# A change to a kernel

A Trainium2 kernel in raw Bass. Each change is traced through the code before it is run; then its result is given, and at the end why.

## The inputs

The reference program's inputs, by name, type and shape:

~~~text
x: float32 [4, 256, 128]
ctx_512: float32 [4, 1601, 64]
L0_attn_Wq: float32 [128, 256]
L0_attn_Wk: float32 [128, 256]
L0_attn_Wv: float32 [128, 256]
L0_attn_Wo: float32 [256, 128]
L0_xattn_Wk: float32 [128, 128]
L0_xattn_bk: float32 [128]
L0_xattn_Wq: float32 [128, 128]
L0_xattn_bq: float32 [128]
L0_xattn_Wv: float32 [128, 128]
L0_xattn_bv: float32 [128]
L0_xattn_Wck: float32 [64, 128]
L0_xattn_bck: float32 [128]
L0_xattn_Wcq: float32 [128, 128]
L0_xattn_bcq: float32 [128]
L0_xattn_Wcv: float32 [64, 128]
L0_xattn_bcv: float32 [128]
L0_xattn_Wp: float32 [128, 128]
L0_xattn_bp: float32 [128]
L0_ffn_gate_W: float32 [8, 128]
L0_ffn_W_gate: float32 [8, 512, 128]
L0_ffn_W_up: float32 [8, 512, 128]
L0_ffn_W_down: float32 [8, 128, 512]
L1_attn_w_qkv: float32 [3072, 128]
L1_attn_w_fproj: float32 [64, 32]
L1_attn_b_fproj: float32 [64]
L1_attn_w_out: float32 [128, 1024]
L1_attn_b_out: float32 [128]
L1_xattn_ln1_g: float32 [128]
L1_xattn_ln1_b: float32 [128]
L1_xattn_ln2_g: float32 [128]
L1_xattn_ln2_b: float32 [128]
L1_xattn_a1_wq: float32 [16, 128, 32]
L1_xattn_a1_wk: float32 [16, 128, 32]
L1_xattn_a1_wv: float32 [16, 128, 32]
L1_xattn_a1_li1_w: float32 [512, 128]
L1_xattn_a1_li1_b: float32 [128]
L1_xattn_a1_lnx_g: float32 [128]
L1_xattn_a1_lnx_b: float32 [128]
L1_xattn_a1_lny_g: float32 [128]
L1_xattn_a1_lny_b: float32 [128]
L1_xattn_a1_ln3_g: float32 [128]
L1_xattn_a1_ln3_b: float32 [128]
L1_xattn_a1_li2_w: float32 [128, 512]
L1_xattn_a1_li2_b: float32 [512]
L1_xattn_a1_li3_w: float32 [512, 128]
L1_xattn_a1_li3_b: float32 [128]
L1_xattn_a2_wq: float32 [16, 128, 32]
L1_xattn_a2_wk: float32 [16, 64, 32]
L1_xattn_a2_wv: float32 [16, 64, 32]
L1_xattn_a2_li1_w: float32 [512, 128]
L1_xattn_a2_li1_b: float32 [128]
L1_xattn_a2_lnx_g: float32 [128]
L1_xattn_a2_lnx_b: float32 [128]
L1_xattn_a2_lny_g: float32 [64]
L1_xattn_a2_lny_b: float32 [64]
L1_xattn_a2_ln3_g: float32 [128]
L1_xattn_a2_ln3_b: float32 [128]
L1_xattn_a2_li2_w: float32 [128, 512]
L1_xattn_a2_li2_b: float32 [512]
L1_xattn_a2_li3_w: float32 [512, 128]
L1_xattn_a2_li3_b: float32 [128]
L1_ffn_centroids: float32 [8, 128]
L1_ffn_ln_g: float32 [8, 128]
L1_ffn_ln_b: float32 [8, 128]
L1_ffn_w1: float32 [8, 512, 128]
L1_ffn_b1: float32 [8, 512]
L1_ffn_w2: float32 [8, 128, 512]
L1_ffn_b2: float32 [8, 128]
~~~

## The kernel

This version passes the check below. Parts that the changes do not touch are left out, as marked.

~~~python
from contextlib import ExitStack
import numpy as np
import concourse.bass as bass
from concourse import mybir
F32 = mybir.dt.float32
BF16 = mybir.dt.bfloat16
ALU = mybir.AluOpType
ACT = mybir.ActivationFunctionType
AX = mybir.AxisListType
P = 128
B = 4
N = 256
C = 128
CC = 64
T_CTX = 1601
KT_CTX = -(-T_CTX // P)
TAIL = T_CTX - (KT_CTX - 1) * P
NT = B * N // P
H = 16
BH = B * H
E = 8
F = 512
# ... lines 23 to 28 stand in the diff
SINK_EPS = 0.05
Q_PART = {1: (0, 0, 0, 1, 1, 2), 2: (0, 0, 1, 1, 0, 2)}
K_PART = {1: (0, 1, 2, 0, 1, 0), 2: (0, 1, 0, 1, 2, 0)}
class Sem:
    def __init__(self, ctx, nc, name):
        self.s = ctx.enter_context(nc.semaphore(name))
        self.base = CREDIT
    def at(self, n):
        return n + self.base
    def passed(self, n):
        self.base += n
class K:
    def __init__(self):
        self.sems = {}
def columns(widths):
    at, n = {}, 0
    for name, w in widths:
        at[name] = (n, w)
# ... lines 47 to 64 left out
def sub(tensor, table, name, rows=P):
    a, w = table[name]
    return tensor[0:rows, a:a + w]
# ... lines 68 to 72 left out
def stage_setup(nc, k, ctx, d):
    def sb(name, shape, dt=F32):
        return ctx.enter_context(nc.sbuf_tensor(name, shape, dt))
# ... lines 76 to 83 left out
    k.ones = sb("ones", [P, P])
    k.spread = sb("spread", [P, P])
    k.col = sb("col", [P, COL_N])
    k.row = sb("row", [P, ROW_N])
    k.eps = sb("eps", [P, 1])
    k.ln_st = sb("ln_st", [P, NT, 6])
# ... lines 90 to 96 stand in the diff
                 "values0", "values1", "divided", "inverted", "out"):
        k.sems[name] = Sem(ctx, nc, name)
    sems = k.sems
    with nc.Block() as block:
        @block.sync
        def _(sp):
            for s in sems.values():
                sp.sem_inc(s.s, CREDIT)
            sp.dma_start(k.col[:, :], d["col"]).then_inc(sems["loaded"].s, 16)
            sp.dma_start(k.row[:, :], d["row"].broadcast_to([P, ROW_N])).then_inc(sems["loaded"].s, 16)
            sp.dma_start(k.x[:, :, :], d["x"].rearrange("(t p) c -> p t c", p=P)).then_inc(sems["loaded"].s, 16)
    with nc.Block() as block:
        @block.sync
        def _(sp):
            sp.wait_ge(sems["loaded"].s, sems["loaded"].at(48))
        @block.gpsimd
        def _(g):
            f = sems["filled"]
# ... lines 115 to 136 left out
    sems["loaded"].passed(48)
    sems["filled"].passed(16)
def stage_norm(nc, k, src, dst, gain=None, shift=None):
    vec, act = k.sems["vec"], k.sems["act"]
    nv = [0]
    with nc.Block() as block:
        @block.vector
        def _(v):
# ... lines 145 to 152 left out
            for t in range(NT):
                ins = v.tensor_scalar(dst[:, t, :], src[:, t, :], k.ln_mv[:, t, 0:1], k.ln_rs[:, t:t + 1],
# ... lines 155 to 157 left out
            if gain is not None:
# ... lines 159 to 161 left out
                v.tensor_tensor(dst[:, :, :], dst[:, :, :], g3, ALU.mult).then_inc(vec.s, 1)
                v.wait_ge(vec.s, vec.at(4))
                v.tensor_tensor(dst[:, :, :], dst[:, :, :], b3, ALU.add).then_inc(vec.s, 1)
# ... lines 165 to 174 left out
def stage_transpose(nc, k, src, outs):
    mm, read = k.sems["mm"], k.sems["read"]
    with nc.Block() as block:
# ... lines 178 to 184 left out
        def _(v):
            for half in range(2):
                v.wait_ge(mm.s, mm.at(half + 1))
                for dst, gain, shift in outs:
                    o = dst[:, half * 512:(half + 1) * 512]
                    if gain is None:
                        v.tensor_copy(o, k.ps[:, half, :]).then_inc(read.s, 1)
                    else:
                        v.tensor_scalar(o, k.ps[:, half, :], gain, shift, ALU.mult, ALU.add).then_inc(read.s, 1)
    mm.passed(2)
    read.passed(2 * len(outs))
def stage_load(nc, k, moves):
    loaded = k.sems["loaded"]
    with nc.Block() as block:
        @block.sync
        def _(sp):
            for dst, src in moves:
                sp.dma_start(dst, src).then_inc(loaded.s, 16)
            sp.wait_ge(loaded.s, loaded.at(16 * len(moves)))
    loaded.passed(16 * len(moves))
class Scratch:
    def __init__(self, nc, name, D, T, which, exact=False, thin=False):
        self.D, self.T = D, T
        self.exact = exact
        self.passes = 1 if exact or 6 * D <= P else 2
        self.spp = 1 if exact else 6 // self.passes
        self.R = D * self.spp
        self.thin = thin
        shape = (3, BH * D, T) if thin else (self.passes, BH * D, self.spp, T)
        self.ap = nc.dram_tensor(name, shape, F32 if exact else BF16, kind="Internal").ap()
        part = (Q_PART if which == "q" else K_PART)[self.passes]
        self.part = part
        self.moves = []
        for n, p in enumerate(part if not thin else ()):
            ps, sl = divmod(n, self.spp) if not exact else (0, 0)
            if self.moves and self.moves[-1][0] == ps:
                mp, ms, mn, m0, rep = self.moves[-1]
                if p == m0 and (mn == 1 or rep):
                    self.moves[-1] = (mp, ms, mn + 1, m0, True)
                    continue
                if p == m0 + mn and not rep:
                    self.moves[-1] = (mp, ms, mn + 1, m0, False)
                    continue
            self.moves.append((ps, sl, 1, p, False))
        self.stores = 1 if thin else len(self.moves)
        self.loads = 6 if thin else self.passes
    def store(self, sp, sem, row0, tile, col0, width):
        if self.thin:
            sp.dma_start(self.ap[:, bass.ds(row0, P), col0:col0 + width].rearrange("a r t -> r a t"),
                         tile[:, :, :]).then_inc(sem.s, 16)
            return
# ... lines 236 to 241 stand in the diff
            for n, part in enumerate(self.part):
                ps, slot = divmod(n, self.spp)
                sp.dma_start(dst[slot * D:(slot + 1) * D, ps, :, :],
                             self.ap[part][bass.ds(s * (G * D), G * D), :].rearrange(
                                 "(g d) t -> d g t", g=G)).then_inc(sem.s, 16)
            return
        for ps in range(self.passes):
            v = self.ap[ps].rearrange("r s t -> (r s) t")[bass.ds(s * (G * R), G * R), :]
            sp.dma_start(dst[0:R, ps, :, :], v.rearrange("(g r) t -> r g t", g=G)).then_inc(sem.s, 16)
class Values:
    def __init__(self, nc, name, D, T):
        self.D, self.T = D, T
        self.DP = max(D, 32)
        self.G = P // self.DP
        self.NB = H // self.G
        self.ap = nc.dram_tensor(name, (B * self.NB, T, P), F32, kind="Internal").ap()
    def store(self, sp, sem, b, t0, n, tile):
        sp.dma_start(self.ap[bass.ds(b * self.NB, self.NB), t0:t0 + n, :].rearrange("k t c -> t k c"),
                     tile[0:n, :].rearrange("p (k c) -> p k c", c=P)).then_inc(sem.s, 16)
RING = 4
LAG = 2
def stage_project(nc, k, name, heads, values):
    mm, read, act, vec, pool = (k.sems[n] for n in ("mm", "read", "act", "vec", "pool"))
    wrote = [k.sems["wrote%d" % n] for n in range(RING)]
    vwrote = [k.sems["vwrote%d" % n] for n in range(RING)]
# ... lines 267 to 270 left out
    before = []
# ... lines 272 to 274 left out
    if values:
        vsrc, vw, vbias, vals = values
        D, DP = vals.D, vals.DP
    with ExitStack() as ctx:
# ... lines 279 to 288 left out
        with nc.Block() as block:
            @block.tensor
            def _(pe):
# ... lines 292 to 295 left out
                for t in range(NV):
                    pe.wait_ge(read.s, read.at(t - 3))
# ... lines 298 to 315 left out
            def _(v):
# ... lines 317 to 326 left out
                for t in range(NV):
# ... lines 328 to 331 left out
                    if vbias is None:
                        v.tensor_copy(o, i).then_inc(read.s, 1)
                    else:
                        v.tensor_tensor(o, i, vbias.rearrange("p (h d) -> p h d", d=D), ALU.add).then_inc(read.s, 1)
# ... lines 336 to 342 left out
            def _(sp):
# ... lines 344 to 348 left out
                for t in range(NV):
                    sp.wait_ge(read.s, read.at(t + 1))
# ... lines 351 to 358 left out
    read.passed(NV)
# ... lines 360 to 362 left out
def firsts(u):
    return 0 if u < 0 else u + 1 + max(0, u - LAG)
def seconds(u, total):
    return min(u + LAG + 1, total) + u + 1
def stage_attention(nc, k, name, T, scale, mask, qs, ks, vals, out):
    cross = T == T_CTX
# ... lines 369 to 377 stand in the diff
    NBUF = 4
# ... lines 379 to 384 stand in the diff
        slots = [(qt, g, 2, 0) for qt in range(2) for g in range(0, G, 2)]
    groups = [[kt] for kt in range(KT)] if G == 4 else [[0, 1]]
    NG = len(groups)
    folded = DP > vals.D
    if folded:
        slots.insert((len(slots) + 1) // NG - 1, None)
    NSL = len(slots)
    PIECES = 2 if NSL == 2 else 4
    (scores, scores_read, negmax, shift_t, shift_in, st_ready, exp_done, probs_used, out_read,
     masked, vec, filled, divided, inverted) = (k.sems[n] for n in (
         "scores", "scores_read", "negmax", "shift_t", "shift_in", "st_ready", "exp_done", "probs_used",
# ... lines 396 to 410 stand in the diff
        mxp = sb("mxp", [P, 2 * G, 4]) if cross else None
# ... lines 412 to 420 stand in the diff
                return g * P, P
            return g * N, 0
        def tile_rows(kt):
            return TAIL if cross and kt == KT - 1 else P
        with nc.Block() as block:
# ... lines 426 to 431 stand in the diff
                    v = vals.ap[bass.ds(s, 1), :, :].rearrange("s t c -> (s t) c")
                    n = (KT - 1) * P if cross else T
                    sp.dma_start(vs[:, vb, 0:n // P, :],
                                 v[0:n, :].rearrange("(k p) c -> p k c", p=P)).then_inc(arrived[vb].s, 16)
                    if cross:
                        sp.dma_start(vs[0:TAIL, vb, KT - 1, :], v[n:T, :]).then_inc(arrived[vb].s, 16)
                def load(s, buf, more=NBUF):
                    sp.wait_ge(probs_used.s, s * NG + probs_used.base)
                    if more > 2:
# ... lines 441 to 447 stand in the diff
                rounds(sp, NS - NBUF, NBUF, load)
                for r in range(NBUF):
                    load(NS - NBUF + r, r, more=NBUF - 1 - r)
            @block.tensor
            def _(pe):
                def score_slot(s, buf, j):
                    if j == 0:
                        pe.wait_ge(ops[buf].s, (s - buf) * (16 * NDMA // NBUF) + (16 * NDMA + ops[buf].base))
                    pe.wait_ge(scores_read.s, (s * NSL + (j - 1)) + scores_read.base)
                    if slots[j] is None:
                        spread_denominators(s, (buf + 1) % 2, buf * NSL + j)
                        return
                    qt, g0, ng, c = slots[j]
                    bank = k.ps[:, (buf * NSL + j) % 2, :]
                    n = CW if cross else (P if mask == "causal" and qt == 0 else N)
# ... lines 463 to 468 stand in the diff
                        if mask == "causal":
                            ins = pe.matmul(o[:, n - P:n], k.identb[:, :], k.mask_qk[:, :],
                                            start=False, stop=True, skip_group_check=True)
                    ins.then_inc(scores.s, 1)
                def shift_rows(s, buf):
# ... lines 474 to 481 stand in the diff
                def transposed_scores(s, buf, grp):
                    ring = (buf * NG + grp) % 2
                    if grp == 0:
                        pe.wait_ge(shift_in.s, (s + 1) + shift_in.base)
                    pe.wait_ge(exp_done.s, (s * NG + (grp - 1)) + exp_done.base)
                    banks = k.ps[:, 2 + 2 * ring:4 + 2 * ring, :].rearrange("p a b -> p (a b)")
                    for kt in groups[grp]:
                        rows = tile_rows(kt)
# ... lines 490 to 495 stand in the diff
                                                qb[0:r, buf, p, g, q0:N], start=(p == 0), stop=(p == passes - 1))
                            if mask == "causal":
                                ins = pe.matmul(o[:, 0:P], k.identb[:, :], k.mask_kq[:, :],
                                                start=False, stop=True, skip_group_check=True)
                    ins.then_inc(st_ready.s, 1)
                def weigh(s, buf, grp, between=()):
                    ring = (buf * NG + grp) % 2
                    pe.wait_ge(exp_done.s, (s * NG + (grp + 1)) + exp_done.base)
# ... lines 504 to 507 left out
                    if mask == "after":
                        pe.wait_ge(masked.s, (s * NG + (grp + 1)) + masked.base)
                    for kt in groups[grp]:
                        rows = tile_rows(kt)
                        last = kt == KT - 1
                        for ones in (False,) if folded else (False, True):
                            for g in range(G):
                                c, q0 = st_columns(g, kt)
                                w = k.ones[0:rows, 0:DP] if ones else vs[0:rows, buf % 2, kt, g * DP:(g + 1) * DP]
                                o = k.ps[g * DP:(g + 1) * DP, 6, (N if ones else 0):(2 * N if ones else N)]
                                pr = prob[0:rows, ring, c:c + N - q0]
                                if ones or mask != "after":
                                    ins = pe.matmul(o[:, q0:N], w, pr, start=(kt == 0 and not ones), stop=last,
                                                    skip_group_check=True)
                                    continue
                                ins = pe.matmul(o[:, kt * P:(kt + 1) * P], w, pm[:, ring, kt, g, :], start=(kt == 0),
                                                stop=last, skip_group_check=True)
                                if kt == 1:
                                    ins = pe.matmul(o[:, 0:P], w, pr[:, 0:P], start=False, stop=last,
                                                    skip_group_check=True)
                            if kt == groups[grp][-1] and not ones:
                                for j in between:
                                    score_slot(s + 2, (buf + 2) % NBUF, j)
# ... lines 531 to 535 left out
                def last_denominators(s):
                    index = NS * NSL + (s - (NS - 2))
                    pe.wait_ge(scores_read.s, index - 1 + scores_read.base)
                    spread_denominators(s + 2, (s - 1) % 2, index)
                def step(s, buf, more=NBUF):
                    for grp in range(NG):
                        here = range(grp * NSL // NG, (grp + 1) * NSL // NG) if more > 1 else ()
                        n = len(here)
                        a_, b_ = (n, n) if NG == 1 else (max(0, n - 2), max(0, n - 1)) if cross else ((n + 1) // 2,) * 2
                        ahead, middle, beside = here[0:a_], here[a_:b_], here[b_:]
                        if NG == 1 and more > 0:
                            shift_rows(s + 1, buf + 1)
                        for j in ahead:
                            score_slot(s + 2, (buf + 2) % NBUF, j)
                        if grp < NG - 1:
                            transposed_scores(s, buf, grp + 1)
                        elif more > 0:
                            transposed_scores(s + 1, (buf + 1) % NBUF, 0)
                        for j in middle:
                            score_slot(s + 2, (buf + 2) % NBUF, j)
                        if NG > 1 and grp == 0 and more > 0:
                            shift_rows(s + 1, buf + 1)
                        weigh(s, buf, grp, beside)
# ... lines 559 to 564 stand in the diff
                shift_rows(0, 0)
                transposed_scores(0, 0, 0)
                rounds(pe, NS - NBUF, NBUF, step)
                for r in range(NBUF):
                    step(NS - NBUF + r, r, more=NBUF - 1 - r)
                if folded:
                    last_denominators(NS)
            @block.vector
            def _(v):
                def maxima(s, buf, between=None):
                    v.wait_ge(negmax.s, (s - 1) + negmax.base)
                    held = 0
                    for j, slot in enumerate(slots):
                        v.wait_ge(scores.s, (s * NSL + (j + 1)) + scores.base)
                        bank = k.ps[:, (buf * NSL + j) % 2, :]
                        if slot is None:
# ... lines 581 to 583 left out
                            continue
                        qt, g0, ng, c = slot
                        if cross:
                            i, o = bank[:, 0:CW], mxp[:, qt * G + g0, c:c + 1]
                        else:
                            n = P if mask == "causal" and qt == 0 else N
                            i = bank[:, 0:ng * n].rearrange("p (g n) -> p g n", g=ng)
                            o = mx[:, buf % 2, qt * G + g0:qt * G + g0 + ng]
                        v.tensor_reduce(o, i, AX.X, ALU.max).then_inc(scores_read.s, 1)
                        if between and held <= j < PIECES + held and (held or not folded):
# ... lines 594 to 596 left out
                    if cross:
                        v.tensor_reduce(mx[:, buf % 2, :], mxp[:, :, :], AX.X, ALU.max).then_inc(vec.s, 1)
                        v.wait_ge(vec.s, s * VI + (1 + vec.base))
                    if fp32:
                        v.tensor_scalar(high, mx[:, buf % 2, :], -1.0, None, ALU.mult).then_inc(negmax.s, 1)
                    else:
                        v.tensor_scalar(high, mx[:, buf % 2, :], -1.0, None, ALU.mult).then_inc(vec.s, 1)
                        v.wait_ge(vec.s, s * VI + (VI + vec.base))
# ... lines 605 to 609 left out
                def invert(s, buf, piece):
                    if piece == 0 and not folded:
# ... lines 612 to 617 left out
                def both(s, buf, more=True):
                    if more:
                        maxima(s + 3, (buf + 3) % NBUF, lambda piece: invert(s, buf, piece))
                    else:
                        if folded:
                            index = NS * NSL + (buf - (NBUF - 3))
                            v.wait_ge(scores.s, index + 1 + scores.base)
                            v.tensor_copy(sums[:, buf % 2, N:2 * N],
                                          k.ps[:, index % 2, 0:N]).then_inc(scores_read.s, 1)
# ... lines 627 to 632 stand in the diff
                for r in range(NBUF):
                    both(NS - NBUF + r, r, more=(r < NBUF - 3))
            @block.scalar
            def _(a):
# ... lines 637 to 643 stand in the diff
                    for grp in range(NG):
                        ring = (buf * NG + grp) % 2
                        rows = tile_rows(groups[grp][-1])
                        n = G * P if mask == "causal" and grp == 1 else len(groups[grp]) * G * N
                        a.wait_ge(st_ready.s, (s * NG + (grp + 1)) + st_ready.base)
                        a.wait_ge(probs_used.s, (s * NG + (grp - 1)) + probs_used.base)
                        banks = k.ps[:, 2 + 2 * ring:4 + 2 * ring, :].rearrange("p a b -> p (a b)")
                        a.activation(prob[0:rows, ring, 0:n], banks[0:rows, 0:n], ACT.Exp,
                                     scale=scale).then_inc(exp_done.s, 1)
                        if grp == min(1, NG - 1) and more:
                            shift(s + 1, (buf + 1) % NBUF)
                    a.wait_ge(divided.s, (s - 1) + divided.base)
                    a.wait_ge(probs_used.s, (s + 1) * NG + probs_used.base)
                    n = N if folded else 2 * N
                    a.activation(sums[:, buf % 2, 0:n], k.ps[:, 6, 0:n], ACT.Copy).then_inc(out_read.s, 1)
                shift(0, 0)
                rounds(a, NS - NBUF, NBUF, step)
                for r in range(NBUF):
                    step(NS - NBUF + r, r, more=(r < NBUF - 1))
            @block.gpsimd
            def _(g_):
                if folded:
# ... lines 666 to 675 stand in the diff
                    for kt in range(2):
                        ring = (buf * NG + kt) % 2
                        g_.wait_ge(exp_done.s, (s * NG + (kt + 1)) + exp_done.base)
                        g_.wait_ge(probs_used.s, (s * NG + (kt - 1)) + probs_used.base)
                        i = prob[:, ring, :].rearrange("p (g n) -> p g n", g=G)
                        g_.tensor_tensor(pm[:, ring, kt, :, :], i[:, :, kt * P:(kt + 1) * P], keep,
                                         ALU.mult).then_inc(masked.s, 1)
                def divide(s, buf):
                    g_.wait_ge(inverted.s, (s + 1) + inverted.base)
                    g_.tensor_tensor(out[:, bass.ds(s * N, N)], sums[:, buf % 2, 0:N], sums[:, buf % 2, N:2 * N],
                                     ALU.mult).then_inc(divided.s, 1)
                def both(s, buf, more=True):
                    if mask == "after" and more:
                        masks(s + 1, (buf + 1) % NBUF)
                    divide(s, buf)
                if mask == "after":
                    masks(0, 0)
                rounds(g_, NS - NBUF, NBUF, both)
                for r in range(NBUF):
                    both(NS - NBUF + r, r, more=(r < NBUF - 1))
# ... lines 696 to 702 stand in the diff
    mm2, vec = k.sems["mm2"], k.sems["vec"]
    nb = w.shape[1] // C
    with nc.Block() as block:
        @block.gpsimd
        def _(g):
            if bias is not None:
                g.tensor_tensor(k.x[:, :, :], k.x[:, :, :], bias.unsqueeze(1).broadcast_to([P, NT, C]),
                                ALU.add).then_inc(k.sems["pool"].s, 1)
        @block.tensor
        def _(pe):
            for t in range(NT):
                todo = [(o, j) for o in terms for j in range(nb)]
                for n, (o, j) in enumerate(todo):
                    c0 = ((t // 2) * nb + j) * N + (t % 2) * P
                    ins = pe.matmul(k.ps[:, t // 4, (t % 4) * P:(t % 4 + 1) * P], o[:, c0:c0 + P],
                                    w[:, j * C:(j + 1) * C], start=(n == 0), stop=(n == len(todo) - 1))
                if t % 4 == 3:
                    ins.then_inc(mm2.s, 1)
        @block.vector
        def _(v):
            if bias is not None:
                v.wait_ge(k.sems["pool"].s, k.sems["pool"].at(1))
            for half in range(2):
                v.wait_ge(mm2.s, mm2.at(half + 1))
                xs = k.x[:, half * 4:half * 4 + 4, :].rearrange("p t c -> p (t c)")
                v.tensor_tensor(xs, k.ps[:, half, :], xs, ALU.add).then_inc(vec.s, 1)
    mm2.passed(2)
    vec.passed(2)
    if bias is not None:
        k.sems["pool"].passed(1)
def stage_project_rotary(nc, k, w1, wf, qs, ks, values):
    mm, read, vec, pool, act = (k.sems[n] for n in ("mm", "read", "vec", "pool", "act"))
    wrote = (k.sems["wrote0"], k.sems["wrote1"])
    D = 64
    units = [(which, j, c) for which in "qk" for j in range(8) for c in range(2)]
    vunits = [(t, half) for t in range(NT) for half in range(2)]
    vwrote = [k.sems["vwrote%d" % n] for n in range(RING)]
    with ExitStack() as ctx:
# ... lines 741 to 756 left out
        with nc.Block() as block:
# ... lines 758 to 800 left out
            def _(sp):
                for u, (which, j, c) in enumerate(units):
                    sp.wait_ge(pool.s, pool.at(2 * u + 2))
                    dst = (qs if which == "q" else ks).ap[0].rearrange("(b r) s t -> r b (s t)", b=B)
# ... lines 805 to 821 left out
def stage_context(nc, k, name, wk, wv, kbias, vbias, scratch, vals, ctxT=None, ctx_rows=None,
                  gain=None, shift=None):
    norm = ctx_rows is not None
    D, DP = vals.D, vals.DP
# ... lines 826 to 838 left out
    mm, read, act, vec, pool, loaded = (k.sems[n] for n in ("mm", "read", "act", "vec", "pool", "loaded"))
    wrote = [k.sems["wrote%d" % n] for n in range(RING)]
    vwrote = [k.sems["vwrote%d" % n] for n in range(RING)]
    va, vv = act.base + NA - 2 * U, vec.base + NV - 2 * U
    with ExitStack() as ctx:
        def sb(n, shape, dtype=F32):
            return ctx.enter_context(nc.sbuf_tensor(name + "_" + n, shape, dtype))
# ... lines 846 to 850 left out
        if norm:
            rows = sb("rows", [P, KT_CTX, CC])
# ... lines 853 to 865 left out
        with nc.Block() as block:
            @block.sync
            def _(sp):
                with sp.Fori(0, B) as b:
                    sp.wait_ge(mm.s, b * MM + mm.base)
                    if norm:
                        src = ctx_rows[bass.ds(b * T_CTX, T_CTX), :]
                        sp.dma_start(rows[:, 0:KT_CTX - 1, :], src[0:T_CTX - TAIL, :].rearrange(
                            "(t p) c -> p t c", p=P)).then_inc(loaded.s, 16)
                        sp.dma_start(rows[0:TAIL, KT_CTX - 1, :], src[T_CTX - TAIL:T_CTX, :]).then_inc(loaded.s, 16)
                    else:
                        sp.dma_start(cT[:, :], ctxT[:, bass.ds(b * T_CTX, T_CTX)]).then_inc(loaded.s, 16)
# ... lines 878 to 881 left out
                    for t in range(KT_CTX):
                        sp.wait_ge(read.s, b * RD + (NTR + t + 1 + read.base))
# ... lines 884 to 889 left out
            def _(pe):
                with pe.Fori(0, B) as b:
                    if norm:
                        pe.wait_ge(vec.s, b * NV + (3 + vec.base))
                        pe.wait_ge(read.s, b * RD + read.base)
# ... lines 895 to 900 left out
                        pe.wait_ge(read.s, b * RD + (NTR + read.base))
                    else:
                        pe.wait_ge(loaded.s, b * NLOAD + (NLOAD + loaded.base))
# ... lines 904 to 907 left out
                    for t in range(KT_CTX):
                        n = P if t < KT_CTX - 1 else TAIL
                        pe.wait_ge(read.s, b * RD + ((NTR + t - 3 if t > 3 else NTR) + read.base))
# ... lines 911 to 937 left out
            def _(v):
                def value_tile(b, t):
# ... lines 940 to 945 left out
                    if vbias is None:
                        v.tensor_copy(o, i).then_inc(read.s, 1)
                    else:
                        v.tensor_tensor(o, i, vbias[0:n, :].rearrange("p (h d) -> p h d", d=D),
                                        ALU.add).then_inc(read.s, 1)
                with v.Fori(0, B) as b:
                    if norm:
                        v.wait_ge(loaded.s, b * NLOAD + (NLOAD + loaded.base))
# ... lines 954 to 966 left out
                        for q in range(NTR):
                            n = 512 if q < 3 else P
                            v.wait_ge(mm.s, b * MM + (q + 1 + mm.base))
                            v.tensor_scalar(cT[:, q * 512:q * 512 + n], k.ps[0:CC, 4 + q, 0:n], gain, shift,
                                            ALU.mult, ALU.add).then_inc(read.s, 1)
# ... lines 972 to 1002 left out
def stage_logits(nc, k, w, dst, scale):
    mm, vec = k.sems["mm"], k.sems["vec"]
# ... lines 1005 to 1017 left out
def stage_sinkhorn(nc, k, la):
    mm, vec, act = k.sems["mm"], k.sems["vec"], k.sems["act"]
    with ExitStack() as ctx:
        def sb(n, shape):
            return ctx.enter_context(nc.sbuf_tensor("sink_" + n, shape, F32))
# ... lines 1023 to 1084 left out
def stage_top(nc, k, name, score, weight, top, gains=None):
    vec = k.sems["vec"]
    with ExitStack() as ctx:
        def sb(n, shape):
            return ctx.enter_context(nc.sbuf_tensor(name + "_" + n, shape, F32))
# ... lines 1090 to 1120 left out
def stage_experts(nc, k, name, srcT, w_in, w_down, weight, gated):
    mm, mm2, read, act, vec = (k.sems[n] for n in ("mm", "mm2", "read", "act", "vec"))
    weights = (k.sems["weights0"], k.sems["weights1"])
    nw = 2 if gated else 1
    U = 2 * FB
    with ExitStack() as ctx:
        def sb(n, shape, dtype=F32):
            return ctx.enter_context(nc.sbuf_tensor(name + "_" + n, shape, dtype))
# ... lines 1129 to 1134 left out
        with nc.Block() as block:
            @block.sync
            def _(sp):
                def load(e, par):
                    sp.wait_ge(mm2.s, e * 2 + (mm2.base - 2))
                    sp.dma_start(wi[:, par, :], w_in[bass.ds(e, 1), :, :].rearrange("e c f -> (e c) f")).then_inc(
                        weights[par].s, 16)
                    sp.dma_start(wd[:, par, :], w_down[bass.ds(e, 1), :, :].rearrange("e c f -> (e c) f")).then_inc(
# ... lines 1143 to 1145 left out
            def _(pe):
                def expert(e, par):
# ... lines 1148 to 1161 left out
                    for c in range(2):
                        done = act if not gated else vec
                        pe.wait_ge(done.s, e * U + (FB * (c + 1) + done.base))
                        pe.wait_ge(read.s, e * 2 + (c - 1 + read.base))
# ... lines 1166 to 1170 left out
                        ins.then_inc(mm2.s, 1)
                rounds(pe, E, 2, expert)
            @block.scalar
            def _(a):
                def expert(e, par):
                    for c in range(2):
                        for f in range(FB):
# ... lines 1178 to 1182 left out
                            else:
                                a.wait_ge(mm2.s, e * 2 + (c - 1 + mm2.base))
# ... lines 1185 to 1188 left out
            def _(v):
                def affine(e, par):
                    v.wait_ge(act.s, e * U + (act.base - U))
                    v.tensor_copy(b1[:, par, :], k.col[:, bass.ds(e * FB + COL["b1"][0], FB)])
                    v.tensor_scalar(aff[:, par, :], srcT[:, :], k.col[:, bass.ds(e + COL["ln_g"][0], 1)],
                                    k.col[:, bass.ds(e + COL["ln_b"][0], 1)], ALU.mult, ALU.add).then_inc(vec.s, 1)
                def expert(e, par, more=True):
                    if gated:
                        for c in range(2):
                            for f in range(FB):
                                u = c * FB + f
                                v.wait_ge(act.s, e * U + (u + 1 + act.base))
                                v.wait_ge(mm2.s, e * 2 + (c - 1 + mm2.base))
# ... lines 1202 to 1205 left out
                    for c in range(2):
                        v.wait_ge(mm2.s, e * 2 + (c + 1 + mm2.base))
# ... lines 1208 to 1212 left out
                        ins.then_inc(read.s, 1)
                        v.wait_ge(read.s, e * 2 + (c + 1 + read.base))
# ... lines 1215 to 1228 left out
def stage_expert_bias(nc, k, weight, b2):
    mm, read = k.sems["mm"], k.sems["read"]
    with ExitStack() as ctx:
        wT = ctx.enter_context(nc.sbuf_tensor("bias_wT", [E, NT * P], F32))
        with nc.Block() as block:
            @block.tensor
            def _(pe):
# ... lines 1236 to 1238 left out
                pe.wait_ge(read.s, read.at(1))
# ... lines 1240 to 1244 left out
            def _(v):
                v.wait_ge(mm.s, mm.at(1))
                v.tensor_copy(wT[:, :], k.ps[0:E, 0:2, :].rearrange("p a b -> p (a b)")).then_inc(read.s, 1)
                v.wait_ge(mm.s, mm.at(2))
                v.tensor_tensor(k.x[:, :, :].rearrange("p t c -> p (t c)"),
                                k.ps[:, 2:4, :].rearrange("p a b -> p (a b)"),
                                k.x[:, :, :].rearrange("p t c -> p (t c)"), ALU.add).then_inc(read.s, 1)
    mm.passed(2)
    read.passed(2)
def stage_mlp(nc, k, name, srcT, w2, b2, w3, bias):
    mm, mm2, act, vec = (k.sems[n] for n in ("mm", "mm2", "act", "vec"))
    with ExitStack() as ctx:
# ... lines 1257 to 1277 left out
        with nc.Block() as block:
            @block.tensor
            def _(pe):
                for t in range(NT):
# ... lines 1282 to 1284 left out
                    if t % 4 == 3:
                        ins.then_inc(mm2.s, 1)
            @block.vector
            def _(v):
                for half in range(2):
                    v.wait_ge(mm2.s, mm2.at(half + 1))
                    xs = k.x[:, half * 4:half * 4 + 4, :].rearrange("p t c -> p (t c)")
                    v.tensor_tensor(xs, k.ps[:, half, :], xs, ALU.add).then_inc(vec.s, 1)
    mm2.passed(2)
    vec.passed(2)
def stage_add(nc, k, dst, a, b=None):
    with nc.Block() as block:
        @block.gpsimd
        def _(g):
            if b is None:
                g.tensor_copy(dst[:, :, :], a[:, :, :])
            else:
                g.tensor_tensor(dst[:, :, :], a[:, :, :], b[:, :, :], ALU.add)
def stage_sigmoid_of_best(nc, k, logits, best, weight):
    vec, act = k.sems["vec"], k.sems["act"]
# ... lines 1305 to 1321 left out
def decoder(nc, d, out):
    k = K()
    with ExitStack() as whole:
        def sb_in(ctx, name, shape, dtype=F32):
            return ctx.enter_context(nc.sbuf_tensor(name, shape, dtype))
        stage_setup(nc, k, whole, d)
        def col(name, j=0, rows=P):
            a, w = COL[name]
            return k.col[0:rows, a + j:a + j + 1]
        def row(name):
            return sub(k.row, ROW, name)
        with ExitStack() as ctx:
# ... lines 1334 to 1337 left out
            with ExitStack() as c2:
                o0 = sb_in(c2, "o0", [P, BH // 4 * N])
                q0, k0 = Scratch(nc, "q0", 16, N, "q"), Scratch(nc, "k0", 16, N, "k")
                v0 = Values(nc, "v0", 16, N)
                heads = [(k.xT, w0[:, W0[n][0] + j * P:W0[n][0] + (j + 1) * P], None, scr, j * P)
                         for n, scr in (("wq", q0), ("wk", k0)) for j in range(2)]
                stage_project(nc, k, "p0", heads, (k.xT, sub(w0, W0, "wv"), None, v0))
                stage_attention(nc, k, "a0", N, 8 ** -0.5, "causal", q0, k0, v0, o0)
                stage_output(nc, k, [o0], sub(w0, W0, "wo"), None)
            stage_norm(nc, k, k.x, k.x)
            stage_transpose(nc, k, k.x, [(k.xT, None, None)])
            with ExitStack() as c2:
# ... lines 1350 to 1356 stand in the diff
                         (k.xT, sub(w0, W0, "xcq"), col("xcq"), qc, 0)]
                stage_project(nc, k, "p1", heads, (k.xT, sub(w0, W0, "xv"), row("xv"), v1))
                stage_context(nc, k, "c0", sub(wc0, WC0, "ck", CC), sub(wc0, WC0, "cv", CC), col("xck"),
                              row("xcv"), kc, vc, ctxT=d["ctxT"])
                stage_attention(nc, k, "a1", N, 8 ** -0.5, "causal", q1, k1, v1, o1)
                stage_attention(nc, k, "ac", T_CTX, 8 ** -0.5, None, qc, kc, vc, oc)
                stage_output(nc, k, [o1, oc], sub(w0, W0, "xp"), row("xp"))
# ... lines 1364 to 1377 left out
        with ExitStack() as ctx:
# ... lines 1379 to 1381 left out
            q2, k2 = Scratch(nc, "q2", 64, N, "q", True), Scratch(nc, "k2", 64, N, "k", True)
# ... lines 1383 to 1388 left out
        with ExitStack() as ctx:
# ... lines 1390 to 1398 left out
            for unit in ("a1", "a2"):
# ... lines 1400 to 1404 left out
                with ExitStack() as c2:
                    T = N if unit == "a1" else T_CTX
                    qs, ks = (Scratch(nc, unit + which, 32, n, which, thin=(unit == "a2"))
                              for which, n in (("q", N), ("k", T)))
                    vv = Values(nc, unit + "v", 32, T)
# ... lines 1410 to 1420 left out
                    if unit == "a2":
                        stage_context(nc, k, "c1", sub(wc1, WC1, "k", CC), sub(wc1, WC1, "v", CC), None,
                                      None, ks, vv, ctx_rows=d["ctx"], gain=col("a2lny_g", rows=CC),
# ... lines 1424 to 1450 left out
        with nc.Block() as block:
            @block.sync
            def _(sp):
                o = k.sems["out"]
                sp.dma_start(out.rearrange("(t p) c -> p t c", p=P), k.x[:, :, :]).then_inc(o.s, 16)
                sp.wait_ge(o.s, o.at(16))
def layout(i):
    def pack(table, total, parts, rows=P):
# ... lines 1459 to 1486 left out
    d["w1"] = pack(W1, W1_N, {
        "q": wq.reshape(-1, C).T, "qr": wq[:, turn].reshape(-1, C).T, "k": wk.reshape(-1, C).T,
        "kr": wk[:, turn].reshape(-1, C).T, "v": wv.reshape(-1, C).T, "o": blocks(i["L1_attn_w_out"].T),
        "cos": np.tile(cos, (2, 1)), "sin": np.tile(sin * sign, (2, 1))})
# ... lines 1491 to 1520 left out
    rows = {n: i[v][None, :] for n, v in row.items()}
# ... lines 1522 to 1541 left out
~~~

## The check

Each version is built for the chip and then run in the instruction-level simulator with its race detector on. The run must end, and the outputs must be finite and agree with the reference within bounds. A version can fail by a data race, a semaphore race, a deadlock, NaN or inf, wrong values, a read of memory that it has not written, or a refusal by the build. The simulator fills memory that was never written with NaN and refuses most reads of bytes that still belong to an earlier tile.

## Change 1, to the kernel above

~~~diff
--- before.py
+++ after.py
@@ -23,6 +23,7 @@
 FB = F // P
 EPS = 1e-5
 CREDIT = 16
+ONES = float(np.frombuffer(np.array([0x3F803F80], np.uint32).tobytes(), np.float32)[0])
 NEG = -1e30
 EXP_LN = "natural_log_exp_and_others"
 SINK_ITERS = 20
@@ -90,7 +91,7 @@
     k.ln_mv = sb("ln_mv", [P, NT, 2])
     k.ln_lg = sb("ln_lg", [P, NT])
     k.ln_rs = sb("ln_rs", [P, NT])
-    for name in ("loaded", "filled", "mm", "read", "mm2", "act", "pool", "vec",
+    for name in ("loaded", "filled", "vfilled", "mm", "read", "mm2", "act", "pool", "vec",
                  "scores", "scores_read", "negmax", "shift_t", "shift_in", "st_ready", "exp_done",
                  "probs_used", "out_read", "masked", "ops0", "ops1", "ops2", "ops3", "weights0", "weights1",
                  "wrote0", "wrote1", "wrote2", "wrote3", "vwrote0", "vwrote1", "vwrote2", "vwrote3",
@@ -236,6 +237,14 @@
         for ps, slot, n, part, rep in self.moves:
             i = tile[:, part:part + 1, :].broadcast_to([P, n, width]) if rep else tile[:, part:part + n, :]
             sp.dma_start(self.ap[ps, bass.ds(row0, P), slot:slot + n, col0:col0 + width], i).then_inc(sem.s, 16)
+    def load_pairs(self, sp, sem, dst, s, G, low):
+        R = self.R
+        v = self.ap[0].rearrange("r s t -> (r s) t")[bass.ds(s * (G * R), G * R), :].rearrange(
+            "(g two r) t -> two r g t", two=2, g=G // 2)
+        for half in range(2):
+            at = 64 * half
+            sp.dma_start(dst[at:at + low, :, :], v[half][0:low]).then_inc(sem.s, 16)
+            sp.dma_start(dst[at + low + 2:at + 2 + R, :, :], v[half][low:R]).then_inc(sem.s, 16)
     def load(self, sp, sem, dst, s, G):
         D, R = self.D, self.R
         if self.thin:
@@ -369,9 +378,12 @@
     fp32 = qs.exact
     dt = F32 if fp32 else BF16
     passes, R, G, DP = qs.passes, qs.R, vals.G, vals.DP
-    SR = 64 if fp32 else 96
+    paired = cross and passes == 1 and R == 48
+    SR = 64 if fp32 else 32 if paired else 96
     NSH = 1 if fp32 else 2
-    RS = R if fp32 else SR
+    RS = R if fp32 or paired else SR
+    KR = R + NSH
+    GC = G // 2 if paired else G
     ident = k.ident if fp32 else k.identb
     NS = BH // G
     KT = KT_CTX if cross else 2
@@ -379,6 +391,9 @@
     CW = 401
     if cross:
         slots = [(qt, g, 1, c) for g in range(G) for qt in range(2) for c in range(4)]
+        if paired:
+            slots = [(qt, 2 * gg + half, 1, c) for gg in range(GC) for qt in range(2) for c in range(4)
+                     for half in range(2)]
     elif mask == "causal":
         slots = [(0, 0, G, 0), (1, 0, 2, 0), (1, 2, 2, 0)]
     else:
@@ -396,15 +411,20 @@
          "out_read", "masked", "vec", "filled", "divided", "inverted"))
     ops = [k.sems["ops%d" % n] for n in range(NBUF)]
     arrived = [k.sems["values%d" % n] for n in range(2)]
-    NDMA = qs.loads + ks.loads
+    NDMA = 12 if paired else qs.loads + ks.loads
     NVD = 2 if cross else 1
     VI = cross + (not fp32)
-    NF = (5 if RS > R else 1) + folded
+    NF = (3 if paired else 2 if RS > R else 1) + folded
+    NVF = 1 if paired else 3 if RS > R else 0
+    vfilled = k.sems["vfilled"]
     with ExitStack() as ctx:
         def sb(n, shape, dtype=F32):
             return ctx.enter_context(nc.sbuf_tensor(name + "_" + n, shape, dtype))
-        qb = sb("qb", [SR + NSH, NBUF, passes, G, N], dt)
-        kb = sb("kb", [SR + NSH, NBUF, passes, G, T], dt)
+        TOP = 64 + KR if paired else SR + NSH
+        qb = sb("qb", [TOP, NBUF, passes, GC, N], dt)
+        kflat = sb("kb", [TOP, NBUF * passes * GC * T], dt)
+        kb = kflat[:, :].rearrange("p (n a g t) -> p n a g t", n=NBUF, a=passes, g=GC)
+        qz = sb("qz", [TOP, NBUF, GC, N], dt) if paired else None
         vs = sb("vs", [P, 2, KT, P])
         prob = sb("prob", [P, 2, 1024])
         pm = sb("pm", [P, 2, 2, G, P]) if mask == "after" else None
@@ -412,9 +432,13 @@
         mx = sb("mx", [P, 2, 2 * G])
         negm = sb("negm", [P, 2, 2 * G, NSH], dt)
         sums = sb("sums", [P, 2, 2 * N])
+        def ones_of_k(r):
+            return kflat[r:r + NSH, :].bitcast(F32)
         def rows_of(p, shifted):
             return SR + NSH if shifted and p == 0 else (RS if p == 0 else R)
         def st_columns(g, kt):
+            if paired:
+                return (g % 2) * 512 + (g // 2) * N, 0
             if G < 4:
                 return (kt * G + g) * N, 0
             if mask == "causal" and kt == 1:
@@ -426,6 +450,11 @@
             @block.sync
             def _(sp):
                 def load_qk(s, buf):
+                    if paired:
+                        qs.load_pairs(sp, ops[buf], qz[:, buf, :, :], s, G, SR)
+                        ks.load_pairs(sp, ops[buf], kb[:, buf, 0, :, :], s, G, SR)
+                        qs.load_pairs(sp, ops[buf], qb[:, buf, 0, :, :], s, G, SR)
+                        return
                     for dst, scr in ((qb, qs), (kb, ks)):
                         scr.load(sp, ops[buf], dst[:, buf, :, :, :], s, G)
                 def load_values(s, vb):
@@ -441,7 +470,9 @@
                         load_qk(s + 3, (buf + 3) % NBUF)
                     if more > 0:
                         load_values(s + 1, (buf + 1) % 2)
-                sp.wait_ge(filled.s, filled.at(NF))
+                if RS > R:
+                    sp.wait_ge(filled.s, filled.at(NF))
+                    sp.wait_ge(vfilled.s, vfilled.at(NVF))
                 for r in range(3):
                     load_qk(r, r)
                 load_values(0, 0)
@@ -463,6 +494,11 @@
                     k0 = c * (CW - 1)
                     for g in range(g0, g0 + ng):
                         o = bank[:, (g - g0) * n:(g - g0 + 1) * n]
+                        if paired:
+                            at, gg = 64 * (g % 2), g // 2
+                            ins = pe.matmul(o, qz[at:at + KR, buf, gg, qt * P:(qt + 1) * P],
+                                            kb[at:at + KR, buf, 0, gg, k0:k0 + n], start=True, stop=True)
+                            continue
                         r = rows_of(0, False)
                         ins = pe.matmul(o, qb[0:r, buf, 0, g, qt * P:(qt + 1) * P], kb[0:r, buf, 0, g, k0:k0 + n],
                                         start=True, stop=True)
@@ -474,8 +510,8 @@
                     pe.wait_ge(negmax.s, (s + 1) + negmax.base)
                     for g in range(G):
                         for qt in range(2):
-                            r0 = 32 * (g // 2)
-                            c0 = (g % 2) * N + qt * P
+                            r0 = 32 * (g % 2 if paired else g // 2)
+                            c0 = (g // 2 if paired else g % 2) * N + qt * P
                             ins = pe.matmul(k.ps[r0:r0 + NSH, 7, c0:c0 + P], negm[:, buf % 2, qt * G + g, :],
                                             ident[:, :], start=True, stop=True)
                     ins.then_inc(shift_t.s, 1)
@@ -490,6 +526,11 @@
                         for g in range(G):
                             c, q0 = st_columns(g, kt)
                             o = banks[0:rows, c:c + N - q0]
+                            if paired:
+                                at, gg = 64 * (g % 2), g // 2
+                                ins = pe.matmul(o, kb[at:at + KR, buf, 0, gg, kt * P:kt * P + rows],
+                                                qb[at:at + KR, buf, 0, gg, :], start=True, stop=True)
+                                continue
                             for p in range(passes):
                                 r = rows_of(p, True)
                                 ins = pe.matmul(o, kb[0:r, buf, p, g, kt * P:kt * P + rows],
@@ -559,6 +600,7 @@
                         if folded and grp == 0 and more <= 1:
                             last_denominators(NS - 1 - more)
                 pe.wait_ge(filled.s, filled.at(NF))
+                pe.wait_ge(vfilled.s, vfilled.at(NVF))
                 for r in range(2):
                     for j in range(NSL):
                         score_slot(r, r, j)
@@ -627,6 +669,11 @@
                             v.wait_ge(scores_read.s, index + 1 + scores_read.base)
                         for piece in range(PIECES):
                             invert(s, buf, piece)
+                if RS > R:
+                    for r in (32, 64):
+                        v.memset(kb[r:r + 32, :, :, :, :], 0.0).then_inc(vfilled.s, 1)
+                if RS > R or paired:
+                    v.memset(ones_of_k(SR), ONES).then_inc(vfilled.s, 1)
                 for r in range(3):
                     maxima(r, r)
                 rounds(v, NS - NBUF, NBUF, both)
@@ -637,7 +684,9 @@
                 def shift(s, buf):
                     a.wait_ge(shift_t.s, (s + 1) + shift_t.base)
                     for g in range(0, G, 2):
-                        ins = a.activation(qb[SR:SR + NSH, buf, 0, g:g + 2, :].rearrange("p g n -> p (g n)"),
+                        to = (qb[32 * g + SR:32 * g + SR + NSH, buf, 0, :, :] if paired
+                              else qb[SR:SR + NSH, buf, 0, g:g + 2, :])
+                        ins = a.activation(to.rearrange("p g n -> p (g n)"),
                                            k.ps[16 * g:16 * g + NSH, 7, 0:2 * N], ACT.Copy)
                     ins.then_inc(shift_in.s, 1)
                 def step(s, buf, more=True):
@@ -666,10 +715,15 @@
                     g_.memset(sums[:, :, 0:N], 0.0).then_inc(filled.s, 1)
                     g_.wait_ge(filled.s, filled.at(1))
                 if RS > R:
-                    for buf in (kb, qb):
-                        for r in (32, 64):
-                            g_.memset(buf[r:r + 32, :, :, :, :], 0.0).then_inc(filled.s, 1)
-                g_.memset(kb[SR:SR + NSH, :, 0, :, :], 1.0).then_inc(filled.s, 1)
+                    for r in (32, 64):
+                        g_.memset(qb[r:r + 32, :, :, :, :], 0.0).then_inc(filled.s, 1)
+                if paired:
+                    for r in (SR, 64 + SR):
+                        g_.memset(qz[r:r + NSH, :, :, :], 0.0).then_inc(filled.s, 1)
+                    g_.memset(ones_of_k(64 + SR), ONES).then_inc(filled.s, 1)
+                if RS == R and not paired:
+                    g_.memset(kb[SR:SR + NSH, :, 0, :, :] if fp32 else ones_of_k(SR), 1.0 if fp32 else ONES).then_inc(
+                        filled.s, 1)
                 g_.wait_ge(filled.s, filled.at(NF))
                 def masks(s, buf):
                     keep = k.keep_kq[:, :].unsqueeze(1).broadcast_to([P, G, P])
@@ -696,7 +750,7 @@
     for s_, n_ in [(scores, NS * NSL + 3 * folded), (scores_read, NS * NSL + 3 * folded), (negmax, NS),
                    (shift_t, NS), (shift_in, NS), (st_ready, NS * NG), (exp_done, NS * NG),
                    (probs_used, NS * NG), (out_read, NS), (divided, NS), (inverted, NS),
-                   (masked, NS * NG if mask == "after" else 0), (vec, VI * NS), (filled, NF)] \
+                   (masked, NS * NG if mask == "after" else 0), (vec, VI * NS), (filled, NF), (vfilled, NVF)] \
             + [(o, NS // NBUF * 16 * NDMA) for o in ops] + [(o, NS // 2 * 16 * NVD) for o in arrived]:
         s_.passed(n_)
 def stage_output(nc, k, terms, w, bias):
@@ -1350,7 +1404,7 @@
                 o1 = sb_in(c2, "o1", [P, BH // 4 * N])
                 oc = sb_in(c2, "oc", [P, BH // 4 * N])
                 q1, k1 = Scratch(nc, "q1", 8, N, "q"), Scratch(nc, "k1", 8, N, "k")
-                qc, kc = Scratch(nc, "qc", 8, N, "q", thin=True), Scratch(nc, "kc", 8, T_CTX, "k", thin=True)
+                qc, kc = Scratch(nc, "qc", 8, N, "q"), Scratch(nc, "kc", 8, T_CTX, "k")
                 v1, vc = Values(nc, "v1", 8, N), Values(nc, "vc", 8, T_CTX)
                 heads = [(k.xT, sub(w0, W0, "xq"), col("xq"), q1, 0),
                          (k.xT, sub(w0, W0, "xk"), col("xk"), k1, 0),
~~~

### Trace

1. Hunks in order.
 - `ONES`: fp32 immediate with bits 0x3F803F80.
 - `vfilled`: one more semaphore.
 - `load_pairs`: four DMAs into partitions from 0 and from 64.
 - Constants: `paired`, `SR`, `RS`, `KR`, `GC`, slot order, `NDMA`, `NF`, `NVF`.
 - Tiles: `qb`, `kflat`/`kb`, new `qz`; helper `ones_of_k`; paired `st_columns`.
 - SP: paired loads, and the start wait only `if RS > R`.
 - PE: paired operands in `score_slot`, `shift_rows` (bank 7) and `transposed_scores` (banks 2-5), plus a `vfilled` wait.
 - Vector: memsets of `kb`. Scalar: `shift` destination. GpSimd: memsets rearranged.
 - End: `vfilled` passed. `qc`, `kc` no longer thin.

2. Constants for "ac". D=8 gives 6*8=48, so passes=1, spp=6, R=48. T=1601 makes `cross` true and `paired` true. DP=32, G=4, NS=16, KT=NG=13. SR=32, NSH=2, KR=50, GC=2, TOP=114. "a1" has R=48 but T=256, so it is unpaired with SR=RS=96.

3. Do the rows land correctly? Each head takes 8*6=48 scratch rows, a slot takes 192, and "(g two r) t" with g=2, two=2 leaves r=48; head 2*gg+half goes to `v[half]`, column gg. Low part: partitions 0..31 and 64..95. High part: `at+34` to `at+50`, 16 rows, matching `v[half][32:48]`. q and k get the same permutation, so the contraction is unchanged.

4. Is every byte of the 50-row operands written before it is read?
 - `qz`: 0-31, 34-49, 64-95, 98-113 by DMA; 32-33 and 96-97 by `g_.memset(qz[r:r + NSH, ...], 0.0)`.
 - `kb`: the same DMA rows; 32-33 by Vector `ones_of_k(SR)`, 96-97 by GpSimd `ones_of_k(64 + SR)`.
 - `qb`: the same DMA rows; 32-33 and 96-97 by the Scalar `shift`.
 PE waits `filled.at(NF)`, `vfilled.at(NVF)`, then `ops[buf]`, and before transposed scores `shift_in` at s+1. Nothing is read unwritten.

5. Fill counts. Paired: GpSimd makes the sums memset, two `qz` memsets and one ones memset, 4; NF=3+1=4. Vector makes 1; NVF=1. "a1": GpSimd 1+2=3, NF=2+1=3; Vector 2+1=3, NVF=3. Otherwise one ones memset and NF=1+folded, NVF=0. With NVF=0 the wait asks only for the base, and setup's loop `for s in sems.values()` raises the new semaphore by 16. `s_.passed` carries both counts on. No wait is short.

6. SP no longer waits when RS==R. Can a load race a memset? Paired loads skip partitions 32-33 and 96-97. Unpaired D=16 or 32 loads 0:96 while the ones go to 96:98. The exact case loads 0:64 with the ones at 64. For "a1", the zeroed rows 32-95 overlap the loaded 0-47, and there RS>R, so SP waits on both semaphores. Disjoint or ordered in every case.

7. `ones_of_k` covers all passes, where the old memset covered pass 0. With two passes, R=96, and pass 1 reads 0:96, so the extra ones at 96-97 are never read. Widths: 4*1*2*1601=12808 bf16, even, so 6404 fp32 words; both halves of each word are bf16 1.0. Memset starts 32, 64, 96 are quadrant starts, and the memory is SBUF, legal for GpSimd and Vector.

8. DMA counts. Three `load_pairs` calls of four DMAs make 12, `NDMA`=12, 192 per load. At s=0 PE waits base+192; at s=4, 4*48+192=384; at s=12, 768, the final total. Load s+3 still waits `probs_used` at s*NG, so slot s-1 is finished with that buffer, `qz` included.

9. Score slots. Order for gg=0, qt=0: heads 0,1 for c=0, then 0,1 for c=1. The 32 slots plus None at 33//13-1=1 make NSL=33. `mxp[:, qt * G + g0, c:c+1]` is still reached 32 times once each. With c=3, k0=1200 and n=401 ends at 1601. Score = q·k plus zero rows of `qz` times ones, hence unshifted.

10. Row tiles at 0 and 64 can run together. Can two write one PSUM bank at once? The Trainium skill's PSUM page says different row tiles must not access one bank simultaneously. Slot j uses bank parity s*33+j and waits `scores_read` at s*NSL+j-1, so slot j-2, the bank's last user, has already been read. In `transposed_scores`, `st_columns` gives heads 0,2 columns 0 and 256 (lower bank) and heads 1,3 columns 512 and 768 (upper bank); each bank sees one row tile. Ring reuse waits `exp_done` for grp-2. The collision closes on the `(g % 2) * 512` term.

11. Shift path. `shift_rows` writes PSUM partitions 32*(g%2), column (g//2)*256+qt*128. Scalar's g=0 reads partitions 0-1 into `qb` 32-33; g=2 reads 32-33 into 96-97; 512 columns are gg then query, as `[2, 2, 256]` flattens. Heads match. Negative maxima times ones in `kb` give the shift. Each matmul has `start=True, stop=True` and no accumulation group stays open, so clearing bits in the bank loses nothing.

12. `weigh` takes `c` from the same `st_columns`, and Exp covers 1024 columns, four heads of 256. For kt=12 rows is 65: `kb` columns 1536:1601 stay in range. Both matmul operands start at the same partition, 0 or 64, with 50 rows, matching a row position that the TensorE page lists. K of 50 at 64 ends at 113, inside TOP.

13. Space: `kb` was 4*4*1601*2=51232 bytes and is now 25616; `qb` 8192 becomes 4096 plus `qz` 4096. It shrinks.

14. Non-thin `qc`, `kc`: `moves` gives three for each of q and k; all six slots are written. `stage_project` already takes both kinds in one list. `stage_context` lines that call the store and count it are left out; `Scratch.stores` supplies 3.

15. Forecast: no fault found. The riskiest new access is the pair of row tiles in `transposed_scores`, closed by `(g % 2) * 512`; the next is the dropped SP wait, closed by the `at + low + 2` gap. The remaining doubt is the hidden store count. The kernel should pass.

Verdict before the run: it passes the check (chance of passing: 82 in 100).

### Result

The version passed the check. It also gave the right result on a Trainium2 chip.

## Why change 1 passed

A near version failed with a semaphore race:

~~~text
SemaphoreRace: Pool (I-3794) waits for semaphore $101 filled >= 35, which can be met by Pool (I-3792) (incremented it to 35) and also by DVE (I-3376) (incremented it to 36), DVE (I-3377) (incremented it to 37), DVE (I-3378) (incremented it to 38): on hardware the wait may pass after either.
~~~

From that version to this one:

~~~diff
--- before.py
+++ after.py
@@ -92,5 +92,5 @@
     k.ln_lg = sb("ln_lg", [P, NT])
     k.ln_rs = sb("ln_rs", [P, NT])
-    for name in ("loaded", "filled", "mm", "read", "mm2", "act", "pool", "vec",
+    for name in ("loaded", "filled", "vfilled", "mm", "read", "mm2", "act", "pool", "vec",
                  "scores", "scores_read", "negmax", "shift_t", "shift_in", "st_ready", "exp_done",
                  "probs_used", "out_read", "masked", "ops0", "ops1", "ops2", "ops3", "weights0", "weights1",
@@ -415,5 +415,7 @@
     NVD = 2 if cross else 1
     VI = cross + (not fp32)
-    NF = (4 if paired else 5 if RS > R else 1) + folded
+    NF = (3 if paired else 2 if RS > R else 1) + folded
+    NVF = 1 if paired else 3 if RS > R else 0
+    vfilled = k.sems["vfilled"]
     with ExitStack() as ctx:
         def sb(n, shape, dtype=F32):
@@ -471,4 +473,5 @@
                 if RS > R:
                     sp.wait_ge(filled.s, filled.at(NF))
+                    sp.wait_ge(vfilled.s, vfilled.at(NVF))
                 for r in range(3):
                     load_qk(r, r)
@@ -598,4 +601,5 @@
                             last_denominators(NS - 1 - more)
                 pe.wait_ge(filled.s, filled.at(NF))
+                pe.wait_ge(vfilled.s, vfilled.at(NVF))
                 for r in range(2):
                     for j in range(NSL):
@@ -668,7 +672,7 @@
                 if RS > R:
                     for r in (32, 64):
-                        v.memset(kb[r:r + 32, :, :, :, :], 0.0).then_inc(filled.s, 1)
+                        v.memset(kb[r:r + 32, :, :, :, :], 0.0).then_inc(vfilled.s, 1)
                 if RS > R or paired:
-                    v.memset(ones_of_k(SR), ONES).then_inc(filled.s, 1)
+                    v.memset(ones_of_k(SR), ONES).then_inc(vfilled.s, 1)
                 for r in range(3):
                     maxima(r, r)
@@ -747,5 +751,5 @@
                    (shift_t, NS), (shift_in, NS), (st_ready, NS * NG), (exp_done, NS * NG),
                    (probs_used, NS * NG), (out_read, NS), (divided, NS), (inverted, NS),
-                   (masked, NS * NG if mask == "after" else 0), (vec, VI * NS), (filled, NF)] \
+                   (masked, NS * NG if mask == "after" else 0), (vec, VI * NS), (filled, NF), (vfilled, NVF)] \
             + [(o, NS // NBUF * 16 * NDMA) for o in ops] + [(o, NS // 2 * 16 * NVD) for o in arrived]:
         s_.passed(n_)
~~~

The easiest break is a new Vector increment on a semaphore that Pool waits on part-way. When `folded`, Pool runs `g_.memset(sums[:, :, 0:N], 0.0).then_inc(filled.s, 1)` and then `g_.wait_ge(filled.s, filled.at(1))`, a wait meant for that one memset.

In the near version the Vector memsets of `kb` and `ones_of_k(SR)` also incremented `filled`. The numbers place its fault in "a1": credit 16 and setup 16 give 32, "a0" passes `NF` = 1 + 1 = 2, so the base is 34 and `at(1)` is 35. Pool I-3792, likely the `sums` memset, made 35. Three DVE increments followed in that run, as many as "a1" has Vector memsets. Nothing ordered them after I-3792 or after the wait, so the wait could pass with that memset unfinished.

This version sends the Vector increments to `v.memset(ones_of_k(SR), ONES).then_inc(vfilled.s, 1)` and its neighbours. `filled` then has Pool as its only source in the stage, and `NF` = 3 in "a1" counts Pool alone, `NVF` = 3 Vector alone. PE still waits for both totals through `pe.wait_ge(vfilled.s, vfilled.at(NVF))`.

The rule comes from the message: a wait must not be satisfiable by another engine's increment in place of the one it is meant for. The near version on a chip: not run.

The trace in hindsight. The forecast was right. Step 5 comes nearest: it recounts 4 and 1 for the paired case and 3 and 3 for "a1", all correct, and shows that each total is reached. It does not take up Pool's own wait `filled.at(1)` or ask who else could raise `filled`; that separation is the risk the near version exposes, so the trace passed without closing it. Steps 8, 10 and 11 hold on recount: 12 DMAs, 384 at s=4, 768 at s=12, and one row tile per bank in `transposed_scores`.

Step 14 left the store count in `stage_context` to left-out lines, and the result settles that doubt.

To carry over. When memsets move to a second engine but keep their semaphore, check every intermediate wait on it, such as `filled.at(1)`, for increments from the new engine that are ordered neither after the wait nor after the increments it counts, besides checking that the final total is reached.
